# A change to a kernel

A Trainium2 kernel in raw Bass. Each change is traced through the code before it is run; then its result is given, and at the end why.

## The inputs

From the reference program:

~~~python
kernel_name = 'mk_conv_preact_d2_conv_nchw512_r4_0ec2b3'
~~~

The reference program's inputs, by name, type and shape:

~~~text
x: float32 [8, 128, 16, 16]
L0_conv_w_qkv: float32 [384, 128]
L0_conv_w_gate: float32 [4, 128]
L0_conv_b_gate: float32 [4]
L1_conv_W_qkv: float32 [128, 128]
L1_conv_b_qkv: float32 [128]
L1_conv_W_proj: float32 [128, 128]
L1_conv_b_proj: float32 [128]
~~~

## The kernel

This version passes the check below.

~~~python
from contextlib import ExitStack
import concourse.bass as bass
from concourse import mybir
P = 128
B, H, W = 8, 16, 16
N = H * W
DIL = (1, 2, 4, 8)
ND = len(DIL)
CD = P // ND
HEADS = 2
HD = CD // HEADS
KK = 9
PHASES = 2
SLOTS = B // PHASES
QP = N // 4
QR = H // 4
GC = 4
H1 = 4
HD1 = P // H1
PAD = [d if d < 4 else 0 for d in DIL]
ROWS = [H + 2 * p for p in PAD]
EPS = 1e-5
SCALE0 = float(HD) ** -0.5
SCALE1 = float(N) ** -0.5
CENTRE_FIRST = (1, 0, 2)
GB = 2
GROUPS = B // GB
NORM_ON_ACT = (4, 6, 1, 3, 5, 7)
NORM_ON_DVE = (2, 3)
POOL_SUMS = (ND, 2)
RSQRT_AFTER = ((1, 0, 4), (1, 1, 0))
F32 = mybir.dt.float32
ALU = mybir.AluOpType
ACT = mybir.ActivationFunctionType
AX = mybir.AxisListType
W_QKV, W_GATE, W_1T, W_PT, W_B1, W_BP, W_BG, W_END = 0, 384, 388, 516, 644, 645, 646, 650
C_ID, C_GRP, C_RED, C_BLK, C_DIL, C_END = 0, 128, 256, 384, 512, 516
def columns(d, ci):
    co = (ci - 1) * d
    return max(0, -co), min(W, W - co), co
def pieces(s):
    d = DIL[s]
    if PAD[s]:
        return [(3, 0, 1, 0, 0, 0, d, H)]
    return [(1, 1, 0, 0, 0, 0, 0, H), (2, 0, 2, d, -d, 0, d, H - d)]
def row_offsets(s, j):
    if PAD[s]:
        return 0, 3
    return (0 if QR * j >= DIL[s] else 1), (3 if QR * j + DIL[s] < H else 2)
def additions(s):
    pairs = [(3 * ci + 1, 3 * ci + ri) for ci, ri in ((1, 0), (0, 0), (1, 2), (0, 2), (2, 0))]
    pairs += [(4, 1), (7, 8), (4, 7)]
    after = [None, None, 0, 1, None, 3, 4, 6]
    return [(t, a, f) for (t, a), f in zip(pairs, after)]
ADDS = len(additions(0))
ADD_NEEDS = (1, 2, 2, 2, 3, 3, 3, 3)
def valid_rows(s, ri):
    if PAD[s]:
        return 0, H
    ro = (ri - 1) * DIL[s]
    return max(0, -ro), min(H, H - ro)
def view(t, offset, dims, p0=0, parts=P):
    step = t[:].ap[0][0]
    return bass.AP(t, p0 * step + offset, [[step, parts]] + [list(x) for x in dims if x[1] > 1])
def build(nc, x, wpack, consts, selc, out):
    with ExitStack() as ctx:
        def sb(name, shape, dtype=F32):
            return ctx.enter_context(nc.sbuf_tensor(name, shape, dtype))
        def sem(name):
            return ctx.enter_context(nc.semaphore(name))
        xt = sb("xt", [P, B, N])
        xn = sb("xn", [P, B, N])
        wp = sb("wp", [P, W_END])
        cs = sb("cs", [P, C_END])
        sel = sb("sel", [P, 2, ND, P])
        q = sb("q", [P, ND, PHASES, N])
        k = [sb(f"k{s}", [P, PHASES, ROWS[s], W]) for s in range(ND)]
        v = [sb(f"v{s}", [P, PHASES, ROWS[s], W]) for s in range(ND)]
        qk = [sb(f"qk{s}", [P, KK, N]) for s in range(ND)]
        pv = [sb(f"pv{s}", [P, KK, N]) for s in range(ND)]
        acc = sb("acc", [P, PHASES, ND, N])
        shifted = sb("shifted", [P, KK, QP])
        expd = sb("expd", [P, KK, QP])
        prob = sb("prob", [P, PHASES, KK, QP])
        smax = sb("smax", [P, QP])
        ssum = sb("ssum", [P, QP])
        srec = sb("srec", [P, QP])
        sums = sb("sums", [P, B, 2])
        sums1 = sb("sums1", [P, B, 2])
        gst = sb("gst", [P, B, 2])
        gsq = sb("gsq", [P, B])
        gvar = sb("gvar", [P, B])
        mhalf = sb("mhalf", [P, B])
        rstd = sb("rstd", [P, B])
        nbias = sb("nbias", [P, B])
        warm = sb("warm", [P, 1])
        pooled = sb("pooled", [P, B])
        pexp = sb("pexp", [P, PHASES, P])
        glog = sb("glog", [P, PHASES, ND])
        gsh = sb("gsh", [P, PHASES, ND])
        gex = sb("gex", [P, PHASES, ND])
        gpick = sb("gpick", [P, PHASES, ND])
        gmax = sb("gmax", [P, PHASES])
        minus = sb("minus", [P, 1])
        per_n = sb("per_n", [P, 1])
        signs = sb("signs", [P, 2])
        gtwo = sb("gtwo", [P, PHASES, ND // 2])
        gsum = sb("gsum", [P, PHASES])
        grec = sb("grec", [P, PHASES])
        gsel = sb("gsel", [P, PHASES])
        gate = sb("gate", [P, PHASES])
        x1 = sb("x1", [P, B, N])
        xn1 = sb("xn1", [P, GROUPS, GB, N])
        pT = sb("pT", [P, GROUPS, GB * 2, P])
        amax = sb("amax", [P, GROUPS, GB])
        ash = sb("ash", [P, GROUPS, GB, HD1])
        aex = sb("aex", [P, GROUPS, GB, HD1])
        asum = sb("asum", [P, GROUPS, GB])
        arec = sb("arec", [P, GROUPS, GB])
        ablk = sb("ablk", [P, GROUPS, GB, P])
        mT = sb("mT", [P, GROUPS, GB, P])
        p1 = sb("p1", [P, GROUPS, GB, N])
        ps = ctx.enter_context(nc.psum_tensor("ps", [P, 8, 512], F32))
        SC = (4, 6)
        ST = 7
        PROJ_BANKS = (0, 1, 2, 3, 6)
        IDLE_BANK = 5
        BANK = (4, 6, 0, 2)
        Q_IN_PSUM = [(0, s, PHASES - 1) for s in range(2, ND)]
        def q_columns(s):
            return 512 * SC[0] + N * (s % 2)
        x_loaded = [sem(f"x_loaded{i}") for i in range(4)]
        w_loaded = sem("w_loaded")
        c_loaded = sem("c_loaded")
        grp_loaded = sem("grp_loaded")
        sel_zeroed = sem("sel_zeroed")
        sel_loaded = sem("sel_loaded")
        halo_zeroed = sem("halo_zeroed")
        dve_settled = sem("dve_settled")
        cells_set = sem("cells_set")
        sum_ready = sem("sum_ready")
        square_ready = sem("square_ready")
        gstats_ready = sem("gstats_ready")
        nbias_ready = sem("nbias_ready")
        var_ready = sem("var_ready")
        rstd_ready = sem("rstd_ready")
        pool_settled = sem("pool_settled")
        xn_ready = sem("xn_ready")
        xn_act_ready = sem("xn_act_ready")
        pexp_ready = sem("pexp_ready")
        glog_ready = sem("glog_ready")
        gate_ready = sem("gate_ready")
        gshift_ready = sem("gshift_ready")
        gexp_ready = sem("gexp_ready")
        proj_ready = sem("proj_ready")
        proj_copied = sem("proj_copied")
        q_ready = sem("q_ready")
        qk_ready = sem("qk_ready")
        scores_ready = sem("scores_ready")
        shift_ready = sem("shift_ready")
        exp_ready = sem("exp_ready")
        prob_ready = sem("prob_ready")
        spread_ready = sem("spread_ready")
        pv_ready = sem("pv_ready")
        added = sem("added")
        dve_added = sem("dve_added")
        restored = sem("restored")
        xn1_act_ready = sem("xn1_act_ready")
        xn1_ready = sem("xn1_ready")
        pT_ready = sem("pT_ready")
        pT_copied = sem("pT_copied")
        att_ready = sem("att_ready")
        ashift_ready = sem("ashift_ready")
        aexp_ready = sem("aexp_ready")
        ablk_ready = sem("ablk_ready")
        mT_ready = sem("mT_ready")
        mT_copied = sem("mT_copied")
        p1_ready = sem("p1_ready")
        p1_copied = sem("p1_copied")
        fin_ready = sem("fin_ready")
        out_ready = sem("out_ready")
        out_stored = sem("out_stored")
        ident = cs[:, C_ID:C_ID + P]
        def group(g):
            first = PHASES * GB * (g % 2) + g // 2
            return slice(first, first + PHASES * (GB - 1) + 1, PHASES)
        def batch(g, i):
            return group(g).start + PHASES * i
        tiles = []
        for ph in range(PHASES):
            tiles += [(kind, s, ph) for s in range(ND) for kind in (0, 1) if (kind, s, ph) not in Q_IN_PSUM]
            tiles += [(2, s, ph) for s in range(ND)]
        def of_phase(ph):
            return slice(ph, B, PHASES)
        def operands(ph, s, n, target, slot):
            ci, ri = divmod(slot, 3)
            c0, c1, _ = columns(DIL[s], ci)
            r0, r1 = valid_rows(s, ri)
            def rect(t):
                return t.rearrange("p (r c) -> p r c", c=W)[:, r0:r1, c0:c1]
            o = rect(acc[:, ph, s, :] if target == 4 else pv[s][:, target, :])
            a = rect(pv[s][:, 4, :]) if n == 0 and PAD[s] else o
            return o, a, rect(pv[s][:, slot, :])
        block = ctx.enter_context(nc.Block())
        @block.sync
        def _(sp):
            xv = x.rearrange("b c n -> c b n")
            for i in range(4):
                first = B // 2 * (i % 2) + i // 2
                bs = slice(first, first + PHASES + 1, PHASES)
                sp.dma_start(xt[:, bs, :], xv[:, bs, :]).then_inc(x_loaded[i], 16)
            sp.dma_start(wp[:], wpack).then_inc(w_loaded, 16)
            sp.wait_ge(sel_zeroed, 1)
            for j in range(4):
                sp.dma_start(sel[32 * j:32 * j + 32, j % 2, :, :], selc).then_inc(sel_loaded, 16)
            for n in range(B):
                b = batch(n // GB, n % GB)
                sp.wait_ge(out_ready, n + 1)
                sp.dma_start(out[b], x1[:, b, :]).then_inc(out_stored, 16)
            sp.wait_ge(out_stored, 16 * B)
        @block.gpsimd
        def _(pool):
            for cell, value in ((mhalf, -0.5), (minus, -1.0), (per_n, 1.0 / N)):
                nc.gpsimd.memset(cell[:], value).then_inc(cells_set, 1)
            nc.gpsimd.memset(sel[:], 0.0).then_inc(sel_zeroed, 1)
            for s in range(ND):
                if PAD[s]:
                    for t in (k[s], v[s]):
                        for r in (0, PAD[s] + H):
                            last = nc.gpsimd.memset(t[:, :, r:r + PAD[s], :], 0.0)
            last.then_inc(halo_zeroed, 1)
            pool_done = [0]
            def link(ins):
                pool_done[0] += 1
                ins.then_inc(pool_settled, 1)
                pool.wait_ge(pool_settled, pool_done[0])
            pool.wait_ge(cells_set, 3)
            def rsqrt(n, bs):
                pool.wait_ge(var_ready, n + 1)
                nc.gpsimd.tensor_tensor(rstd[:, bs], gvar[:, bs], mhalf[:, bs], ALU.pow).then_inc(rstd_ready, 1)
            for ph in range(PHASES):
                rsqrt(ph, of_phase(ph))
            pool.wait_ge(nbias_ready, PHASES)
            link(nc.gpsimd.tensor_tensor(pooled[:], sums[:, :, 0], view(per_n, 0, [[0, B]]), ALU.mult))
            link(nc.gpsimd.tensor_tensor(pooled[:], pooled[:], rstd[:], ALU.mult))
            link(nc.gpsimd.tensor_tensor(pooled[:], pooled[:], nbias[:], ALU.add))
            for ph in range(PHASES):
                dst = pexp[:, ph, :].rearrange("p (i j h) -> p i j h", j=SLOTS, h=HEADS)
                nc.gpsimd.tensor_copy(dst, view(pooled, ph, [[0, P // (SLOTS * HEADS)], [PHASES, SLOTS], [0, HEADS]])
                                      ).then_inc(pexp_ready, 1)
            pool.wait_ge(gexp_ready, 1)
            pool.wait_ge(c_loaded, 32)
            nc.gpsimd.tensor_tensor(gpick[:], gex[:], view(cs, C_DIL, [[0, PHASES], [1, ND]]), ALU.mult)
            link(nc.gpsimd.tensor_tensor(gtwo[:], gex[:, :, 0:2], gex[:, :, 2:4], ALU.add))
            link(nc.gpsimd.tensor_tensor(gsum[:], gtwo[:, :, 0], gtwo[:, :, 1], ALU.add))
            link(nc.gpsimd.tensor_tensor(grec[:], gsum[:], view(minus, 0, [[0, PHASES]]), ALU.pow))
            link(nc.gpsimd.tensor_tensor(gpick[:, :, 0:2], gpick[:, :, 0:2], gpick[:, :, 2:4], ALU.add))
            link(nc.gpsimd.tensor_tensor(gsel[:], gpick[:, :, 0], gpick[:, :, 1], ALU.add))
            nc.gpsimd.tensor_tensor(gate[:], gsel[:], grec[:], ALU.mult).then_inc(gate_ready, 1)
            base = 0
            for ph in range(PHASES):
                for s in range(POOL_SUMS[ph]):
                    for n, (target, slot, after) in enumerate(additions(s)):
                        chunk = 12 * ph + 3 * s + ADD_NEEDS[n]
                        if n == 0 or ADD_NEEDS[n] > ADD_NEEDS[n - 1]:
                            pool.wait_ge(pv_ready, chunk)
                        if after is not None:
                            pool.wait_ge(added, base + after + 1)
                        o, a, b = operands(ph, s, n, target, slot)
                        nc.gpsimd.tensor_tensor(o, a, b, ALU.add).then_inc(added, 1)
                        if (ph, s, n) in RSQRT_AFTER:
                            g = RSQRT_AFTER.index((ph, s, n))
                            rsqrt(PHASES + g, group(g))
                    base += ADDS
            for g in range(len(RSQRT_AFTER), GROUPS):
                rsqrt(PHASES + g, group(g))
        @block.scalar
        def _(act):
            act.dma_start(cs[:, C_GRP:C_GRP + P], consts[:, C_GRP:C_GRP + P]).then_inc(grp_loaded, 16)
            act.wait_ge(cells_set, 1)
            nc.scalar.activation(warm[:], mhalf[:, 0:1], ACT.Exp)
            def square_sum(n):
                ph, j = divmod(n, SLOTS)
                b = PHASES * j + ph
                act.wait_ge(x_loaded[n // 2], 16)
                nc.scalar.activation(xn1[:, b // GB, b % GB, :], xt[:, b, :], ACT.Square,
                                     accum_out=sums[:, b, 1:2]).then_inc(square_ready, 1)
            def load_consts():
                act.dma_start(cs[:, C_ID:C_ID + P], consts[:, C_ID:C_ID + P]).then_inc(c_loaded, 16)
                act.dma_start(cs[:, C_RED:C_END], consts[:, C_RED:C_END]).then_inc(c_loaded, 16)
            def first_norm(b):
                act.wait_ge(nbias_ready, b % PHASES + 1)
                nc.scalar.activation(xn[:, b, :], xt[:, b, :], ACT.Identity, bias=nbias[:, b:b + 1],
                                     scale=rstd[:, b:b + 1]).then_inc(xn_act_ready, 1)
            def copy_tile(n):
                kind, s, ph = tiles[n]
                if n == 0:
                    act.wait_ge(halo_zeroed, 1)
                act.wait_ge(proj_ready, n + 1)
                src = ps[:, PROJ_BANKS[n % len(PROJ_BANKS)], 0:N]
                if kind == 0:
                    nc.scalar.copy(q[:, s, ph, :], src).then_inc(proj_copied, 1)
                else:
                    dst = (k, v)[kind - 1][s][:, ph, PAD[s]:PAD[s] + H, :]
                    nc.scalar.copy(dst, src.rearrange("p (r c) -> p r c", c=W)).then_inc(proj_copied, 1)
            def gate_exp():
                act.wait_ge(gshift_ready, 1)
                nc.scalar.activation(gex[:], gsh[:], ACT.Exp).then_inc(gexp_ready, 1)
            def softmax_exp(ph):
                act.wait_ge(shift_ready, ph + 1)
                if ph:
                    act.wait_ge(prob_ready, ph)
                nc.scalar.activation(expd[:], shifted[:], ACT.Exp, scale=SCALE0).then_inc(exp_ready, 1)
            def squares(g):
                for i in range(GB):
                    b = batch(g, i)
                    act.wait_ge(sum_ready, B + GB * g + i + 1)
                    nc.scalar.activation(pT[:, g, 2 * i:2 * i + 2, :].rearrange("p t n -> p (t n)"), x1[:, b, :],
                                         ACT.Square, accum_out=sums1[:, b, 1:2]).then_inc(square_ready, 1)
            def norm(g, i):
                act.wait_ge(nbias_ready, PHASES + g + 1)
                b = batch(g, i)
                nc.scalar.activation(xn1[:, g, i, :], x1[:, b, :], ACT.Identity, bias=nbias[:, b:b + 1],
                                     scale=rstd[:, b:b + 1]).then_inc(xn1_act_ready, 1)
            def copy_projection(g, i):
                act.wait_ge(p1_ready, GB * g + i + 1)
                nc.scalar.activation(p1[:, g, i, :], ps[:, BANK[g] + i, 0:N], ACT.Identity,
                                     bias=wp[:, W_B1:W_B1 + 1]).then_inc(p1_copied, 1)
            def copy_pT(g, i):
                act.wait_ge(pT_ready, GB * g + i + 1)
                nc.scalar.copy(pT[:, g, 2 * i:2 * i + 2, :].rearrange("p a n -> p (a n)"),
                               ps[:, BANK[g] + i, 0:N]).then_inc(pT_copied, 1)
            def attention_exp(g):
                act.wait_ge(ashift_ready, g + 1)
                nc.scalar.activation(aex[:, g], ash[:, g], ACT.Exp, scale=SCALE1).then_inc(aexp_ready, 1)
            def copy_fused(g, i):
                act.wait_ge(mT_ready, GB * g + i + 1)
                nc.scalar.copy(mT[:, g, i, :], ps[:, BANK[g] + i, 0:P]).then_inc(mT_copied, 1)
            for n in range(8):
                square_sum(n)
            first_norm(4)
            first_norm(6)
            for n in range(4):
                copy_tile(n)
            first_norm(1)
            first_norm(3)
            copy_tile(4)
            load_consts()
            copy_tile(5)
            copy_tile(6)
            first_norm(5)
            first_norm(7)
            for n in range(7, 11):
                copy_tile(n)
            gate_exp()
            for n in range(11, 18):
                copy_tile(n)
            softmax_exp(0)
            for n in range(18, len(tiles)):
                copy_tile(n)
            softmax_exp(1)
            squares(0)
            squares(1)
            for i in range(2):
                norm(0, i)
            for i in range(2):
                norm(1, i)
            for i in range(2):
                copy_projection(0, i)
            copy_projection(1, 0)
            for i in range(2):
                copy_pT(0, i)
            copy_projection(1, 1)
            for i in range(2):
                copy_pT(1, i)
            attention_exp(0)
            squares(2)
            attention_exp(1)
            copy_fused(0, 0)
            squares(3)
            copy_fused(0, 1)
            copy_fused(1, 0)
            for i in range(2):
                copy_projection(2, i)
            copy_fused(1, 1)
            for i in range(2):
                copy_pT(2, i)
            for i in range(2):
                copy_projection(3, i)
            attention_exp(2)
            for i in range(2):
                copy_pT(3, i)
            copy_fused(2, 0)
            attention_exp(3)
            copy_fused(2, 1)
            for i in range(2):
                copy_fused(3, i)
        @block.vector
        def _(dve):
            settled = [0]
            def link(ins):
                settled[0] += 1
                ins.then_inc(dve_settled, 1)
                dve.wait_ge(dve_settled, settled[0])
            link(nc.vector.memset(signs[:, 0:1], -1.0))
            link(nc.vector.memset(signs[:, 1:2], 1.0))
            t = qk[0][:].rearrange("p (a i) (r c) -> p a (i r) c", i=3, c=W)
            nc.vector.memset(t[:, 0, :, 0:DIL[0]], 0.0)
            link(nc.vector.memset(t[:, 2, :, W - DIL[0]:W], 0.0))
            def norm_variance(n, bs, bank):
                dve.wait_ge(gstats_ready, n + 1)
                count = len(range(B)[bs])
                link(nc.vector.tensor_tensor(gst[:, bs, :], ps[:, bank, 0:2 * count].rearrange("p (b t) -> p b t", t=2),
                                             view(signs, 0, [[0, count], [1, 2]]), ALU.mult))
                link(nc.vector.tensor_tensor(gsq[:, bs], gst[:, bs, 0], gst[:, bs, 0], ALU.mult))
                nc.vector.scalar_tensor_tensor(out=gvar[:, bs], in0=gst[:, bs, 1], scalar=EPS, in1=gsq[:, bs],
                                               op0=ALU.add, op1=ALU.subtract).then_inc(var_ready, 1)
            def norm_bias(n, bs):
                dve.wait_ge(rstd_ready, n + 1)
                nc.vector.tensor_tensor(nbias[:, bs], gst[:, bs, 0], rstd[:, bs], ALU.mult).then_inc(nbias_ready, 1)
            def first_variance(ph):
                norm_variance(ph, of_phase(ph), ST)
            def first_norm_bias(ph):
                norm_bias(ph, of_phase(ph))
            def second_variance(g):
                norm_variance(PHASES + g, group(g), BANK[g])
            def second_norm_bias(g):
                norm_bias(PHASES + g, group(g))
            def channel_sum(n):
                ph, j = divmod(n, SLOTS)
                b = PHASES * j + ph
                dve.wait_ge(x_loaded[n // 2], 16)
                nc.vector.tensor_reduce(sums[:, b, 0:1], xt[:, b, :], AX.X, ALU.add).then_inc(sum_ready, 1)
            def first_norm(b):
                dve.wait_ge(nbias_ready, b % PHASES + 1)
                nc.vector.tensor_scalar(xn[:, b, :], xt[:, b, :], rstd[:, b:b + 1], nbias[:, b:b + 1],
                                        ALU.mult, ALU.add).then_inc(xn_ready, 1)
            def gate_shift():
                dve.wait_ge(glog_ready, 1)
                link(nc.vector.tensor_tensor(glog[:], ps[:, ST, 32:32 + PHASES * ND].rearrange("p (h s) -> p h s", s=ND),
                                             view(wp, W_BG, [[0, PHASES], [1, ND]]), ALU.add))
                link(nc.vector.tensor_reduce(gmax[:], glog[:], AX.X, ALU.max))
                nc.vector.tensor_tensor(gsh[:], glog[:], view(gmax, 0, [[1, PHASES], [0, ND]]),
                                        ALU.subtract).then_inc(gshift_ready, 1)
            def multiply_qk(ph, s, ci):
                if ci == 0:
                    dve.wait_ge(proj_copied, tiles.index((1, s, ph)) + 1)
                if ph and ci == 0:
                    dve.wait_ge(scores_ready, s + 1)
                in_psum = (0, s, ph) in Q_IN_PSUM
                if in_psum and ci == 0:
                    dve.wait_ge(q_ready, len(Q_IN_PSUM))
                c0, c1, co = columns(DIL[s], ci)
                for n, ri, dri, r0, dr, a0, da, rows in pieces(s):
                    o = view(qk[s], (3 * ci + ri) * N + r0 * W + c0, [[dri * N + dr * W, n], [W, rows], [1, c1 - c0]])
                    a = view(ps if in_psum else q, (q_columns(s) if in_psum else (s * PHASES + ph) * N) + r0 * W + c0,
                             [[dr * W, n], [W, rows], [1, c1 - c0]])
                    b = view(k[s], (ph * ROWS[s] + a0) * W + c0 + co, [[da * W, n], [W, rows], [1, c1 - c0]])
                    last = nc.vector.tensor_tensor(o, a, b, ALU.mult)
                if ci == 2:
                    last.then_inc(qk_ready, 1)
            def softmax_shift(ph):
                dve.wait_ge(scores_ready, ND * (ph + 1))
                link(nc.vector.tensor_reduce(smax[:], view(ps, 512 * SC[ph], [[1, QP], [256, 3], [QP, 3]]), AX.XY, ALU.max))
                if ph:
                    dve.wait_ge(exp_ready, ph)
                nc.vector.tensor_tensor(shifted[:].rearrange("p (c r) n -> p c r n", r=3),
                                        view(ps, 512 * SC[ph], [[256, 3], [QP, 3], [1, QP]]),
                                        view(smax, 0, [[0, 3], [0, 3], [1, QP]]), ALU.subtract).then_inc(shift_ready, 1)
            def softmax_divide(ph):
                dve.wait_ge(exp_ready, ph + 1)
                link(nc.vector.tensor_reduce(ssum[:], view(expd, 0, [[1, QP], [QP, KK]]), AX.X, ALU.add))
                link(nc.vector.reciprocal(srec[:], ssum[:]))
                dve.wait_ge(gate_ready, 1)
                nc.vector.scalar_tensor_tensor(out=prob[:, ph, :, :], in0=expd[:], scalar=gate[:, ph:ph + 1],
                                               in1=view(srec, 0, [[0, KK], [1, QP]]), op0=ALU.mult, op1=ALU.mult
                                               ).then_inc(prob_ready, 1)
            def multiply_pv(ph, s, chunk):
                ci = CENTRE_FIRST[chunk]
                c = 12 * ph + 3 * s + chunk
                if chunk == 0:
                    dve.wait_ge(proj_copied, tiles.index((2, s, ph)) + 1)
                dve.wait_ge(spread_ready, c + 1)
                if ph and chunk == 0:
                    dve.wait_ge(added, ADDS * (s + 1))
                c0, c1, co = columns(DIL[s], ci)
                nc_ = c1 - c0
                for n, ri, dri, r0, dr, a0, da, rows in pieces(s):
                    o = view(pv[s], (3 * ci + ri) * N + r0 * W + c0, [[dri * N + dr * W, n], [W, rows], [1, nc_]])
                    if ci == 1 and n == 1:
                        o = view(acc, (ph * ND + s) * N, [[W, rows], [1, nc_]])
                    a = view(ps, 1024 * (c % 2) + 64 * r0 + W * ri + c0, [[W * dri + 64 * dr, n], [64, rows], [1, nc_]])
                    b = view(v[s], (ph * ROWS[s] + a0) * W + c0 + co, [[da * W, n], [W, rows], [1, nc_]])
                    last = nc.vector.tensor_tensor(o, a, b, ALU.mult)
                last.then_inc(pv_ready, 1)
            def add_neighbours(ph, s):
                done = ADDS * (s - POOL_SUMS[ph])
                for n, (target, slot, after) in enumerate(additions(s)):
                    if n == 0 or ADD_NEEDS[n] > ADD_NEEDS[n - 1]:
                        dve.wait_ge(pv_ready, 12 * ph + 3 * s + ADD_NEEDS[n])
                    if after is not None:
                        dve.wait_ge(dve_added, done + after + 1)
                    o, a, b = operands(ph, s, n, target, slot)
                    nc.vector.tensor_tensor(o, a, b, ALU.add).then_inc(dve_added, 1)
            def first_residual(g):
                for i in range(GB):
                    dve.wait_ge(restored, GB * g + i + 1)
                    b = batch(g, i)
                    nc.vector.scalar_tensor_tensor(out=x1[:, b, :], in0=ps[:, BANK[g] + i, 0:N], scalar=1.0,
                                                   in1=xt[:, b, :], op0=ALU.mult, op1=ALU.add,
                                                   accum_out=sums1[:, b, 0:1]).then_inc(sum_ready, 1)
            def attention_shift(g):
                dve.wait_ge(att_ready, g + 1)
                att = ps[:, BANK[g]:BANK[g] + GB, 0:HD1]
                link(nc.vector.tensor_reduce(amax[:, g], att, AX.X, ALU.max))
                nc.vector.tensor_tensor(ash[:, g], att, view(amax, GB * g, [[1, GB], [0, HD1]]),
                                        ALU.subtract).then_inc(ashift_ready, 1)
            def attention_divide(g):
                dve.wait_ge(aexp_ready, g + 1)
                link(nc.vector.tensor_reduce(asum[:, g], aex[:, g], AX.X, ALU.add))
                link(nc.vector.reciprocal(arec[:, g], asum[:, g]))
                for i in range(GB):
                    nc.vector.scalar_tensor_tensor(out=ablk[:, g, i, :].rearrange("p (h e) -> p h e", h=H1),
                                                   in0=view(aex, (GB * g + i) * HD1, [[0, H1], [1, HD1]]),
                                                   scalar=arec[:, g, i:i + 1], in1=view(cs, C_BLK, [[HD1, H1], [1, HD1]]),
                                                   op0=ALU.mult, op1=ALU.mult).then_inc(ablk_ready, 1)
            def second_residual(g, i):
                dve.wait_ge(fin_ready, GB * g + i + 1)
                b = batch(g, i)
                nc.vector.scalar_tensor_tensor(out=x1[:, b, :], in0=ps[:, BANK[g] + i, 0:N],
                                               scalar=wp[:, W_BP:W_BP + 1], in1=x1[:, b, :], op0=ALU.add,
                                               op1=ALU.add).then_inc(out_ready, 1)
            def norm(g, i):
                b = batch(g, i)
                dve.wait_ge(nbias_ready, PHASES + g + 1)
                nc.vector.tensor_scalar(xn1[:, g, i, :], x1[:, b, :], rstd[:, b:b + 1], nbias[:, b:b + 1],
                                        ALU.mult, ALU.add).then_inc(xn1_ready, 1)
            for n in range(5):
                channel_sum(n)
            first_variance(0)
            for n in range(5, 8):
                channel_sum(n)
            first_norm_bias(0)
            first_norm(0)
            first_norm(2)
            first_variance(1)
            first_norm_bias(1)
            for i in range(3):
                multiply_qk(0, 0, i)
            for i in range(3):
                multiply_qk(0, 1, i)
            for i in range(2):
                multiply_qk(0, 2, i)
            gate_shift()
            multiply_qk(0, 2, 2)
            for i in range(3):
                multiply_qk(0, 3, i)
            for i in range(2):
                multiply_qk(1, 0, i)
            softmax_shift(0)
            multiply_qk(1, 0, 2)
            multiply_qk(1, 1, 0)
            softmax_divide(0)
            for i in range(1, 3):
                multiply_qk(1, 1, i)
            multiply_qk(1, 2, 0)
            for i in range(3):
                multiply_pv(0, 0, i)
            for i in range(1, 3):
                multiply_qk(1, 2, i)
            for i in range(2):
                multiply_pv(0, 1, i)
            for i in range(3):
                multiply_qk(1, 3, i)
            multiply_pv(0, 1, 2)
            for i in range(3):
                multiply_pv(0, 2, i)
            softmax_shift(1)
            for i in range(2):
                multiply_pv(0, 3, i)
            softmax_divide(1)
            multiply_pv(0, 3, 2)
            for i in range(3):
                multiply_pv(1, 0, i)
            multiply_pv(1, 1, 0)
            first_residual(0)
            multiply_pv(1, 1, 1)
            second_variance(0)
            first_residual(1)
            multiply_pv(1, 1, 2)
            second_variance(1)
            for i in range(2):
                multiply_pv(1, 2, i)
            second_norm_bias(0)
            second_norm_bias(1)
            multiply_pv(1, 2, 2)
            multiply_pv(1, 3, 0)
            add_neighbours(1, 2)
            for i in range(1, 3):
                multiply_pv(1, 3, i)
            add_neighbours(1, 3)
            attention_shift(0)
            attention_shift(1)
            first_residual(2)
            attention_divide(0)
            first_residual(3)
            second_variance(2)
            attention_divide(1)
            second_norm_bias(2)
            second_variance(3)
            for i in range(2):
                norm(2, i)
            second_norm_bias(3)
            for i in range(2):
                norm(3, i)
            for i in range(2):
                second_residual(0, i)
            attention_shift(2)
            attention_divide(2)
            attention_shift(3)
            second_residual(1, 0)
            attention_divide(3)
            second_residual(1, 1)
            for i in range(2):
                second_residual(2, i)
            for i in range(2):
                second_residual(3, i)
        @block.tensor
        def _(pe):
            def mm(o, w, m, start=True, stop=True):
                return nc.tensor.matmul(o, w, m, start=start, stop=stop)
            def keep_clock(n, bank=IDLE_BANK):
                for _ in range(n):
                    mm(ps[:, bank, 0:P], xt[:, 0, 0:P], xt[:, 0, 0:P])
            def first_stats(ph):
                if ph == 0:
                    pe.wait_ge(grp_loaded, 16)
                else:
                    pe.wait_ge(var_ready, ph)
                pe.wait_ge(sum_ready, SLOTS * (ph + 1))
                pe.wait_ge(square_ready, SLOTS * (ph + 1))
                mm(ps[:, ST, 0:2 * SLOTS].rearrange("p (j t) -> p j t", t=2), cs[:, C_GRP:C_GRP + P],
                   sums[:, of_phase(ph), :]).then_inc(gstats_ready, 1)
            def project(n):
                kind, s, ph = tiles[n]
                if n == 0:
                    pe.wait_ge(w_loaded, 16)
                bank = PROJ_BANKS[n % len(PROJ_BANKS)]
                if n >= len(PROJ_BANKS):
                    pe.wait_ge(proj_copied, n - len(PROJ_BANKS) + 1)
                w0 = W_QKV + P * kind + CD * s
                for j in range(SLOTS):
                    b = PHASES * j + ph
                    if n % (3 * ND) == 0:
                        every = [PHASES * i + h for h in range(PHASES) for i in range(SLOTS)]
                        same = [x for x in every if (x in NORM_ON_ACT) == (b in NORM_ON_ACT)]
                        pe.wait_ge(xn_act_ready if b in NORM_ON_ACT else xn_ready, same.index(b) + 1)
                    last = mm(ps[32 * j:32 * j + 32, bank, 0:N], wp[:, w0:w0 + CD], xn[:, b, :])
                last.then_inc(proj_ready, 1)
            def project_query(s):
                pe.wait_ge(shift_ready, 1)
                for j in range(SLOTS):
                    last = mm(view(ps, q_columns(s), [[1, N]], 32 * j, 32), wp[:, W_QKV + CD * s:W_QKV + CD * s + CD],
                              xn[:, PHASES * j + PHASES - 1, :])
                last.then_inc(q_ready, 1)
            def gate_logits():
                pe.wait_ge(pexp_ready, PHASES)
                pe.wait_ge(var_ready, PHASES)
                for ph in range(PHASES):
                    last = mm(ps[:, ST, 32 + ND * ph:32 + ND * ph + ND], pexp[:, ph, :], wp[:, W_GATE:W_GATE + ND])
                last.then_inc(glog_ready, 1)
            def sum_scores(ph, s):
                if s == 0 and ph:
                    pe.wait_ge(proj_copied, len(tiles))
                    pe.wait_ge(gshift_ready, 1)
                if s == 0 and ph == 0:
                    pe.wait_ge(c_loaded, 32)
                pe.wait_ge(qk_ready, ND * ph + s + 1)
                w = cs[:, C_RED + 32 * s:C_RED + 32 * s + 32]
                for ci, n in ((0, 2), (2, 1)) if s == 0 else ((0, 1), (1, 1), (2, 1)):
                    c0, c1, _ = columns(DIL[s], ci) if s else (0, W, 0)
                    for j in range(4):
                        i0, i1 = row_offsets(s, j)
                        def dims(offset, slot):
                            if s == 0:
                                return [[offset, n], [slot, 3], [1, QP]]
                            return [[slot, i1 - i0], [W, QR], [1, c1 - c0]]
                        o = view(ps, 512 * SC[ph] + 256 * ci + QP * i0 + c0, dims(256, QP), 32 * j, 32)
                        m = view(qk[s], (3 * ci + i0) * N + QP * j + c0, dims(3 * N, N))
                        last = mm(o, w, m, start=(s == 0), stop=(s == ND - 1 and ci > 0))
                last.then_inc(scores_ready, 1)
            def spread(ph, s, chunk):
                ci = CENTRE_FIRST[chunk]
                c = 12 * ph + 3 * s + chunk
                if c % 12 == 0:
                    pe.wait_ge(prob_ready, ph + 1)
                if c == 0:
                    pe.wait_ge(sel_loaded, 64)
                    pe.wait_ge(proj_copied, len(tiles))
                if c >= 2:
                    pe.wait_ge(pv_ready, c - 1)
                c0, c1, _ = columns(DIL[s], ci)
                for j in (0, 2, 1, 3):
                    i0, i1 = row_offsets(s, j)
                    dims = lambda slot, row: [[slot, i1 - i0], [row, QR], [1, c1 - c0]]
                    o = view(ps, 1024 * (c % 2) + 64 * QR * j + W * i0 + c0, dims(W, 64))
                    half = 64 * (j // 2)
                    m = view(prob, (ph * KK + 3 * ci + i0) * QP + c0, dims(QP, W), half, 64)
                    last = mm(o, sel[half:half + 64, j % 2, s, :], m)
                last.then_inc(spread_ready, 1)
            def restore(ph):
                pe.wait_ge(added, ADDS * sum(POOL_SUMS[:ph + 1]))
                if ph == 0:
                    pe.wait_ge(shift_ready, PHASES)
                    pe.wait_ge(qk_ready, ND * PHASES)
                else:
                    pe.wait_ge(dve_added, ADDS * (ND - POOL_SUMS[ph]))
                    pe.wait_ge(pv_ready, 12 * PHASES)
                for s in range(ND):
                    for j in range(SLOTS):
                        rows = slice(32 * j, 32 * j + 32)
                        last = mm(ps[32 * s:32 * s + 32, BANK[2 * ph] + j, 0:N], ident[rows, rows], acc[rows, ph, s, :])
                        if s == ND - 1:
                            last.then_inc(restored, 1)
            def group_stats(g):
                pe.wait_ge(sum_ready, B + GB * (g + 1))
                pe.wait_ge(square_ready, B + GB * (g + 1))
                mm(ps[:, BANK[g], 0:2 * GB].rearrange("p (i t) -> p i t", t=2), cs[:, C_GRP:C_GRP + P],
                   sums1[:, group(g), :]).then_inc(gstats_ready, 1)
            def project_second(g, i):
                if g in NORM_ON_DVE:
                    pe.wait_ge(xn1_ready, GB * (g - NORM_ON_DVE[0]) + i + 1)
                else:
                    pe.wait_ge(xn1_act_ready, GB * g + i + 1)
                mm(ps[:, BANK[g] + i, 0:N], wp[:, W_1T:W_1T + P], xn1[:, g, i, :]).then_inc(p1_ready, 1)
            def transpose(g, i):
                pe.wait_ge(p1_copied, GB * g + i + 1)
                for t in range(2):
                    last = nc.tensor.transpose(ps[:, BANK[g] + i, P * t:P * t + P],
                                               p1[:, g, i, P * t:P * t + P], ident)
                last.then_inc(pT_ready, 1)
            def attention(g):
                for i in range(GB):
                    pe.wait_ge(pT_copied, GB * g + i + 1)
                    for t in range(2):
                        for h in range(H1):
                            w = pT[:, g, 2 * i + t, HD1 * h:HD1 * h + HD1]
                            last = mm(ps[32 * h:32 * h + 32, BANK[g] + i, 0:HD1], w, w,
                                      start=(t == 0), stop=(t == 1))
                last.then_inc(att_ready, 1)
            def fuse(g, i):
                pe.wait_ge(ablk_ready, GB * g + i + 1)
                mm(ps[:, BANK[g] + i, 0:P], ablk[:, g, i, :], wp[:, W_PT:W_PT + P]).then_inc(mT_ready, 1)
            def finish(g, i):
                pe.wait_ge(mT_copied, GB * g + i + 1)
                mm(ps[:, BANK[g] + i, 0:N], mT[:, g, i, :], p1[:, g, i, :]).then_inc(fin_ready, 1)
            pe.wait_ge(x_loaded[0], 16)
            keep_clock(4)
            first_stats(0)
            keep_clock(5)
            first_stats(1)
            for n in range(11):
                project(n)
            gate_logits()
            sum_scores(0, 0)
            project(11)
            project(12)
            sum_scores(0, 1)
            project(13)
            project(14)
            for i in range(2, 4):
                sum_scores(0, i)
            for n in range(15, 18):
                project(n)
            for i in range(2, ND):
                project_query(i)
            for n in range(18, len(tiles)):
                project(n)
            sum_scores(1, 0)
            for i in range(2):
                spread(0, 0, i)
            keep_clock(3)
            spread(0, 0, 2)
            for i in range(2):
                spread(0, 1, i)
            sum_scores(1, 1)
            keep_clock(1)
            spread(0, 1, 2)
            spread(0, 2, 0)
            sum_scores(1, 2)
            keep_clock(1)
            for i in range(1, 3):
                spread(0, 2, i)
            sum_scores(1, 3)
            for i in range(2):
                spread(0, 3, i)
            keep_clock(2)
            spread(0, 3, 2)
            keep_clock(6)
            for i in range(3):
                spread(1, 0, i)
            spread(1, 1, 0)
            restore(0)
            spread(1, 1, 1)
            group_stats(0)
            spread(1, 1, 2)
            group_stats(1)
            for i in range(2):
                spread(1, 2, i)
            keep_clock(2, BANK[1] + 1)
            spread(1, 2, 2)
            keep_clock(1, BANK[1] + 1)
            spread(1, 3, 0)
            for i in range(2):
                project_second(0, i)
            for i in range(2):
                project_second(1, i)
            for i in range(2):
                transpose(0, i)
            for i in range(1, 3):
                spread(1, 3, i)
            transpose(1, 0)
            attention(0)
            transpose(1, 1)
            attention(1)
            pe.wait_ge(pv_ready, 12 * PHASES)
            keep_clock(3, BANK[2])
            restore(1)
            fuse(0, 0)
            group_stats(2)
            finish(0, 0)
            group_stats(3)
            fuse(0, 1)
            for i in range(2):
                fuse(1, i)
            finish(0, 1)
            for i in range(2):
                project_second(2, i)
            project_second(3, 0)
            for i in range(2):
                transpose(2, i)
            project_second(3, 1)
            attention(2)
            for i in range(2):
                transpose(3, i)
            finish(1, 0)
            attention(3)
            for i in range(2):
                fuse(2, i)
            finish(1, 1)
            for i in range(2):
                finish(2, i)
            for i in range(2):
                fuse(3, i)
            for i in range(2):
                finish(3, i)
def kernel(**inputs):
    import numpy as np
    import concourse.bacc as bacc
    from concourse.bass_utils import run_bass_kernel_spmd
    def get(name):
        return np.asarray(inputs[name])
    wpack = np.concatenate([
        get("L0_conv_w_qkv").T, get("L0_conv_w_gate").T, get("L1_conv_W_qkv").T, get("L1_conv_W_proj").T,
        get("L1_conv_b_qkv")[:, None], get("L1_conv_b_proj")[:, None],
        np.broadcast_to(get("L0_conv_b_gate"), (P, ND))], axis=1)
    p = np.arange(P)
    score = np.arange(32)
    head_of = 2 * (p // CD) + p % CD // HD
    reduce_ = np.zeros((P, ND, 32), np.float32)
    for s in range(ND):
        reduce_[p, s, 8 * s + head_of] = 1
    consts = np.concatenate([
        np.eye(P, dtype=np.float32), (p[:, None] // GC == p // GC).astype(np.float32) / (GC * N), reduce_.reshape(P, -1),
        (p[:, None] // HD1 == p // HD1).astype(np.float32),
        (p[:, None] % 32 // 8 == np.arange(ND)).astype(np.float32)], axis=1)
    selc = np.zeros((32, ND, P), np.float32)
    for s in range(ND):
        selc[:, s, :] = score[:, None] == 8 * s + head_of
    arrays = {"x_dram": np.ascontiguousarray(get("x").reshape(B, P, N)),
              "wpack_dram": np.ascontiguousarray(wpack), "consts_dram": np.ascontiguousarray(consts),
              "selc_dram": selc}
    nc = bacc.Bacc("TRN2", target_bir_lowering=False, num_devices=1)
    args = [nc.dram_tensor(n, a.shape, mybir.dt.from_np(a.dtype), kind="ExternalInput").ap() for n, a in arrays.items()]
    out = nc.dram_tensor("out_dram", (B, P, N), F32, kind="ExternalOutput").ap()
    build(nc, *args, out)
    r = run_bass_kernel_spmd(nc, [arrays], core_ids=[0])
    return r.results[0]["out_dram"].reshape(B, P, H, W)
~~~

## The check

Each version is built for the chip and then run in the instruction-level simulator with its race detector on. The run must end, and the outputs must be finite and agree with the reference within bounds. A version can fail by a data race, a semaphore race, a deadlock, NaN or inf, wrong values, a read of memory that it has not written, or a refusal by the build. The simulator fills memory that was never written with NaN and refuses most reads of bytes that still belong to an earlier tile.

## Change 1, to the kernel above

~~~diff
--- before.py
+++ after.py
@@ -34,7 +34,7 @@
 ACT = mybir.ActivationFunctionType
 AX = mybir.AxisListType
 W_QKV, W_GATE, W_1T, W_PT, W_B1, W_BP, W_BG, W_END = 0, 384, 388, 516, 644, 645, 646, 650
-C_ID, C_GRP, C_RED, C_BLK, C_DIL, C_END = 0, 128, 256, 384, 512, 516
+C_ID, C_GRP, C_RED, C_BLK, C_DIL, C_NEG, C_END = 0, 128, 256, 384, 512, 516, 644
 def columns(d, ci):
     co = (ci - 1) * d
     return max(0, -co), min(W, W - co), co
@@ -79,11 +79,9 @@
         qk = [sb(f"qk{s}", [P, KK, N]) for s in range(ND)]
         pv = [sb(f"pv{s}", [P, KK, N]) for s in range(ND)]
         acc = sb("acc", [P, PHASES, ND, N])
-        shifted = sb("shifted", [P, KK, QP])
         expd = sb("expd", [P, KK, QP])
         prob = sb("prob", [P, PHASES, KK, QP])
         smax = sb("smax", [P, QP])
-        ssum = sb("ssum", [P, QP])
         srec = sb("srec", [P, QP])
         sums = sb("sums", [P, B, 2])
         sums1 = sb("sums1", [P, B, 2])
@@ -157,8 +155,10 @@
         q_ready = sem("q_ready")
         qk_ready = sem("qk_ready")
         scores_ready = sem("scores_ready")
+        max_ready = sem("max_ready")
         shift_ready = sem("shift_ready")
         exp_ready = sem("exp_ready")
+        ssum_ready = sem("ssum_ready")
         prob_ready = sem("prob_ready")
         spread_ready = sem("spread_ready")
         pv_ready = sem("pv_ready")
@@ -310,7 +310,8 @@
                 act.wait_ge(shift_ready, ph + 1)
                 if ph:
                     act.wait_ge(prob_ready, ph)
-                nc.scalar.activation(expd[:], shifted[:], ACT.Exp, scale=SCALE0).then_inc(exp_ready, 1)
+                nc.scalar.activation(expd[:].rearrange("p (c r) n -> p c (r n)", r=3),
+                                     view(ps, 512 * SC[ph], [[256, 3], [1, 3 * QP]]), ACT.Exp, scale=SCALE0).then_inc(exp_ready, 1)
             def squares(g):
                 for i in range(GB):
                     b = batch(g, i)
@@ -353,10 +354,10 @@
             for n in range(7, 11):
                 copy_tile(n)
             gate_exp()
-            for n in range(11, 18):
+            for n in range(11, 17):
                 copy_tile(n)
             softmax_exp(0)
-            for n in range(18, len(tiles)):
+            for n in range(17, len(tiles)):
                 copy_tile(n)
             softmax_exp(1)
             squares(0)
@@ -459,18 +460,15 @@
                     last = nc.vector.tensor_tensor(o, a, b, ALU.mult)
                 if ci == 2:
                     last.then_inc(qk_ready, 1)
-            def softmax_shift(ph):
+            def softmax_max(ph):
                 dve.wait_ge(scores_ready, ND * (ph + 1))
-                link(nc.vector.tensor_reduce(smax[:], view(ps, 512 * SC[ph], [[1, QP], [256, 3], [QP, 3]]), AX.XY, ALU.max))
                 if ph:
-                    dve.wait_ge(exp_ready, ph)
-                nc.vector.tensor_tensor(shifted[:].rearrange("p (c r) n -> p c r n", r=3),
-                                        view(ps, 512 * SC[ph], [[256, 3], [QP, 3], [1, QP]]),
-                                        view(smax, 0, [[0, 3], [0, 3], [1, QP]]), ALU.subtract).then_inc(shift_ready, 1)
+                    dve.wait_ge(shift_ready, ph)
+                nc.vector.tensor_reduce(smax[:], view(ps, 512 * SC[ph], [[1, QP], [256, 3], [QP, 3]]), AX.XY,
+                                        ALU.max).then_inc(max_ready, 1)
             def softmax_divide(ph):
-                dve.wait_ge(exp_ready, ph + 1)
-                link(nc.vector.tensor_reduce(ssum[:], view(expd, 0, [[1, QP], [QP, KK]]), AX.X, ALU.add))
-                link(nc.vector.reciprocal(srec[:], ssum[:]))
+                dve.wait_ge(ssum_ready, ph + 1)
+                link(nc.vector.reciprocal(srec[:], ps[:, SC[ph] + 1, 0:QP]))
                 dve.wait_ge(gate_ready, 1)
                 nc.vector.scalar_tensor_tensor(out=prob[:, ph, :, :], in0=expd[:], scalar=gate[:, ph:ph + 1],
                                                in1=view(srec, 0, [[0, KK], [1, QP]]), op0=ALU.mult, op1=ALU.mult
@@ -557,25 +555,24 @@
                 multiply_qk(0, 3, i)
             for i in range(2):
                 multiply_qk(1, 0, i)
-            softmax_shift(0)
+            softmax_max(0)
             multiply_qk(1, 0, 2)
-            multiply_qk(1, 1, 0)
+            for i in range(3):
+                multiply_qk(1, 1, i)
             softmax_divide(0)
-            for i in range(1, 3):
-                multiply_qk(1, 1, i)
-            multiply_qk(1, 2, 0)
+            for i in range(3):
+                multiply_qk(1, 2, i)
             for i in range(3):
                 multiply_pv(0, 0, i)
-            for i in range(1, 3):
-                multiply_qk(1, 2, i)
             for i in range(2):
                 multiply_pv(0, 1, i)
             for i in range(3):
                 multiply_qk(1, 3, i)
             multiply_pv(0, 1, 2)
-            for i in range(3):
+            multiply_pv(0, 2, 0)
+            softmax_max(1)
+            for i in range(1, 3):
                 multiply_pv(0, 2, i)
-            softmax_shift(1)
             for i in range(2):
                 multiply_pv(0, 3, i)
             softmax_divide(1)
@@ -658,7 +655,7 @@
                     last = mm(ps[32 * j:32 * j + 32, bank, 0:N], wp[:, w0:w0 + CD], xn[:, b, :])
                 last.then_inc(proj_ready, 1)
             def project_query(s):
-                pe.wait_ge(shift_ready, 1)
+                pe.wait_ge(exp_ready, 1)
                 for j in range(SLOTS):
                     last = mm(view(ps, q_columns(s), [[1, N]], 32 * j, 32), wp[:, W_QKV + CD * s:W_QKV + CD * s + CD],
                               xn[:, PHASES * j + PHASES - 1, :])
@@ -689,6 +686,17 @@
                         m = view(qk[s], (3 * ci + i0) * N + QP * j + c0, dims(3 * N, N))
                         last = mm(o, w, m, start=(s == 0), stop=(s == ND - 1 and ci > 0))
                 last.then_inc(scores_ready, 1)
+            def shift_scores(ph):
+                pe.wait_ge(max_ready, ph + 1)
+                for first, n in ((0, 2), (2, 1)):
+                    last = nc.tensor.matmul(view(ps, 512 * SC[ph] + 256 * first, [[256, n], [1, 3 * QP]]), cs[:, C_NEG:C_NEG + P],
+                              view(smax, 0, [[0, n], [0, 3], [1, QP]]), start=False, stop=True, skip_group_check=True)
+                last.then_inc(shift_ready, 1)
+            def sum_exponentials(ph):
+                pe.wait_ge(exp_ready, ph + 1)
+                for slot in range(KK):
+                    last = mm(ps[:, SC[ph] + 1, 0:QP], ident, expd[:, slot, :], start=(slot == 0), stop=(slot == KK - 1))
+                last.then_inc(ssum_ready, 1)
             def spread(ph, s, chunk):
                 ci = CENTRE_FIRST[chunk]
                 c = 12 * ph + 3 * s + chunk
@@ -711,7 +719,7 @@
             def restore(ph):
                 pe.wait_ge(added, ADDS * sum(POOL_SUMS[:ph + 1]))
                 if ph == 0:
-                    pe.wait_ge(shift_ready, PHASES)
+                    pe.wait_ge(prob_ready, PHASES)
                     pe.wait_ge(qk_ready, ND * PHASES)
                 else:
                     pe.wait_ge(dve_added, ADDS * (ND - POOL_SUMS[ph]))
@@ -770,11 +778,15 @@
             project(14)
             for i in range(2, 4):
                 sum_scores(0, i)
-            for n in range(15, 18):
+            for n in range(15, 17):
                 project(n)
+            shift_scores(0)
+            for n in range(17, 20):
+                project(n)
+            sum_exponentials(0)
             for i in range(2, ND):
                 project_query(i)
-            for n in range(18, len(tiles)):
+            for n in range(20, len(tiles)):
                 project(n)
             sum_scores(1, 0)
             for i in range(2):
@@ -788,15 +800,15 @@
             spread(0, 1, 2)
             spread(0, 2, 0)
             sum_scores(1, 2)
-            keep_clock(1)
+            sum_scores(1, 3)
+            spread(0, 2, 1)
+            shift_scores(1)
+            spread(0, 2, 2)
+            spread(0, 3, 0)
+            sum_exponentials(1)
             for i in range(1, 3):
-                spread(0, 2, i)
-            sum_scores(1, 3)
-            for i in range(2):
                 spread(0, 3, i)
-            keep_clock(2)
-            spread(0, 3, 2)
-            keep_clock(6)
+            keep_clock(5)
             for i in range(3):
                 spread(1, 0, i)
             spread(1, 1, 0)
@@ -873,7 +885,7 @@
     consts = np.concatenate([
         np.eye(P, dtype=np.float32), (p[:, None] // GC == p // GC).astype(np.float32) / (GC * N), reduce_.reshape(P, -1),
         (p[:, None] // HD1 == p // HD1).astype(np.float32),
-        (p[:, None] % 32 // 8 == np.arange(ND)).astype(np.float32)], axis=1)
+        (p[:, None] % 32 // 8 == np.arange(ND)).astype(np.float32), -np.eye(P, dtype=np.float32)], axis=1)
     selc = np.zeros((32, ND, P), np.float32)
     for s in range(ND):
         selc[:, s, :] = score[:, None] == 8 * s + head_of
~~~

### Trace

1. The hunks, in order.
 - Constants: `C_NEG` = 516 and `C_END` = 644, so `cs` grows by 128 columns.
 - Buffers: `shifted` and `ssum` go. SBUF changes by +512, -2304 and -256 bytes per partition, so it shrinks.
 - Semaphores: `max_ready` and `ssum_ready` are new.
 - ACT `softmax_exp` reads PSUM at `512 * SC[ph]` (banks 4/5, then 6/7). Its place moves from after tile 17 to after tile 16.
 - DVE: `softmax_shift` becomes `softmax_max`. `softmax_divide` takes the reciprocal of `ps[:, SC[ph] + 1, 0:QP]`. The qk/pv order changes.
 - PE: `project_query` waits on `exp_ready`. `shift_scores` and `sum_exponentials` are new. `restore(0)` waits on `prob_ready`. The order changes and some `keep_clock` calls go.
 - Host: `-np.eye(P)` is appended to `consts`.

2. Constants. The host widths are 128+128+128+128+4+128 = 644, and the negative identity starts at 516 = `C_NEG`. `load_consts` copies `C_RED:C_END`, which now ends at 644. `sum_scores(0, 0)` waits `c_loaded` 32 before any `shift_scores`, and `ident` comes with the same two DMAs. `C_DIL` is still 512. Closed.

3. Does `shift_scores` add, or overwrite? It has `start=False`. Per the Trainium skill's PSUM page, a matmul without `first_mm` adds where the bit is set. For ph 0, `sum_scores(0, 0)` has start=True and writes bank 4 columns 0-191 and 256-447, then bank 5 columns 0-191 in a separate matmul, for each j. That covers all four quadrants, and `row_offsets(0, j)` is (0, 3), so every slot is written. No later starting matmul may hit banks 4/5 before the shift. Projections 11-16 use `PROJ_BANKS` 0,1,2,3,6, and no `keep_clock` stands there. For ph 1 (banks 6/7), what follows `sum_scores(1, 0)` is spreads in banks 0-3 and `keep_clock` in bank 5. The bits stay set, so the shift adds.

4. Operands of the shift. For first=0, n=2 the output is [[256,2],[1,192]], 384 columns inside one bank. The moving side is [[0,2],[0,3],[1,64]], also 384. For first=2, n=1 the size-1 dim is dropped: offset 512, 192 columns, against [[0,3],[1,64]]. The element order agrees: slot r, then column. Weight -I is symmetric with K = M = 128, so each partition gets -smax of itself. `smax` is written on all 128 partitions. The dimension structures differ (2x192 against 2x3x64) while the counts agree. Whether the builder demands equal shapes is not printed; the Trainium skill does not say. `skip_group_check=True` addresses the add after an earlier stop. Some build risk remains here.

5. The exponential. The source is [[256,3],[1,192]], the destination `p c (r n)` = [P,3,192], matching. Slot 3c+r sits at 256c+64r, the `sum_scores` layout. ACT may read fp32 PSUM. It waits `shift_ready` ph+1, incremented by the last shift matmul; the skill's TensorE page says matmuls complete in program order, so the earlier one is covered too. The mathematics is exp(scale*(score-max)), as before.

6. Sum of exponentials. Nine matmuls, start at slot 0, stop at slot 8, go to `SC[ph] + 1` columns 0:64: bank 5, then bank 7. Do they destroy scores still being read? They wait `exp_ready` ph+1, and DVE's max read preceded the shift through `max_ready`. Closed. The reciprocal waits `ssum_ready` and reads fp32 PSUM, then `link` orders `srec` for the multiply.

7. Bank 5 is also `IDLE_BANK`. Can `keep_clock` overwrite the denominator or collide with the reciprocal? After `sum_exponentials(0)` PE runs queries (bank 4), projections 20 and 21, `sum_scores(1, 0)` and `spread(0, 0, 0)`. That spread does `pe.wait_ge(prob_ready, ph + 1)`, and prob follows the linked reciprocal. `keep_clock(3)` comes after it. For ph 1 the denominator is in bank 7, while `keep_clock(5)` uses bank 5. Closed by the `prob_ready` wait.

8. Bank 4 reuse. `project_query` overwrites scores of ph 0. ACT was the last reader, and `exp_ready` 1 covers it; DVE's max came before through `max_ready`. `restore(0)` writes banks 4-7. `prob_ready` 2 covers the bank 7 reciprocal and the exp of banks 6/7, and `qk_ready` 8 covers the queries in bank 4. Bank 7's old gate logits are guarded by `gshift_ready` in `sum_scores(1, 0)`.

9. SBUF reuse. `smax` for ph 1 waits `shift_ready` 1, so PE has finished reading it. `expd` for ph 1 waits `prob_ready` 1, reached only after `ssum_ready` 1, so both the PE and DVE reads are over. DVE reads `expd` without waiting on `exp_ready`, but `ssum_ready` follows PE's wait on it. `srec` is rewritten long after the ph 0 multiply, which `prob_ready` 1 -> exp 2 -> `ssum_ready` 2 also orders.

10. Cycle around softmax 0. There are 22 tiles: (0,0,1)=12, (1,0,1)=13, (1,1,1)=15, (1,2,1)=16, (1,3,1)=17. PE projects through 16 and then needs `max_ready` 1. DVE needs scores 4 (already issued) and 14 copies for `multiply_qk(1, 0)`. ACT copies through 16 before its exp, so it supplies them. PE then shifts; projections 17-19 need copies 13, 14, 15, all among the 17 made. `sum_exponentials(0)` needs exp 1, which ACT can do. Projections 20 and 21 need 16 and 17 copies. DVE runs `multiply_qk(1, 1)` (16 copies, scores 2), then divide. `multiply_qk(1, 2)` needs `q_ready` 2, which PE reaches without DVE. No cycle.

11. Middle stretch. `spread(0, 0, 2)` needs pv 1 and `spread(0, 1, 1)` needs pv 3. `sum_scores(1, 1)` needs qk 6, `spread(0, 2, 0)` pv 5, `sum_scores(1, 2)` qk 7. `sum_scores(1, 3)` needs qk 8: DVE gives it after five pv chunks, which needed only spread 5. DVE then does pv chunk 5 and chunk 6 (spread 7, already issued) and waits scores 8, available.

12. End of softmax 1. `spread(0, 2, 1)` needs pv 6, available. The shift needs max 2, available. `spread(0, 2, 2)` needs pv 7 and `spread(0, 3, 0)` pv 8; DVE chunk 7 needs spread 8, already out. `sum_exponentials(1)` needs exp 2, with prob 1 long met. `spread(0, 3, 1)` needs pv 9 and `spread(0, 3, 2)` pv 10; DVE chunks 8 and 9 need spreads 9 and 10. DVE chunk 10 follows spread 11, then divide 1 has `ssum_ready` 2, then chunk 11. `spread(1, 0, 0)` gets prob 2. No hang.

13. Semaphores. `max_ready` rises only on DVE, `shift_ready` and `ssum_ready` only on PE, each in queue order. `dve_settled` counts follow `link`, so removed links leave no stale threshold.

14. Weighing. No race, cycle, stale read or value fault was found. The riskiest new access is the denominator in bank 5, shared with `keep_clock`, closed by the `prob_ready` wait in `spread(0, 0, 0)`. The residual risk is the builder's view of the shift's differing dimension lists. The forecast is a pass.

Verdict before the run: it passes the check (chance of passing: 85 in 100).

### Result

The version passed the check. It also gave the right result on a Trainium2 chip.

## Why change 1 passed

A near version deadlocked:

~~~text
DeadlockException: Deadlock detected!
simulate(): machine quiescent with 21 timeline(s) still parked — deadlock:
  core 0 I-122: parked on SemWait { wait: SyncWait { sync_type: semaphore, id: 137, ant_name: Some("pv_ready"), wait_mode: sem_ge_imm, wait_value: Some(1), wait_reg: None }, receive_overhead_ns: 35 }
  core 0 I-308: parked on SemWait { wait: SyncWait { sync_type: semaphore, id: 126, ant_name: Some("proj_ready"), wait_mode: sem_ge_imm, wait_value: Some(22), wait_reg: None }, receive_overhead_ns: 8 }
[cut]
~~~

From that version to this one:

~~~diff
--- before.py
+++ after.py
@@ -787,5 +787,6 @@
             for i in range(2, ND):
                 project_query(i)
-            project(20)
+            for n in range(20, len(tiles)):
+                project(n)
             sum_scores(1, 0)
             for i in range(2):
~~~

The new PE order splits the second-phase projections around `shift_scores(0)` and `sum_exponentials(0)`, so a tile is easily dropped. The code gives 24 tiles less the 2 in `Q_IN_PSUM`, so `len(tiles)` is 22. The PE issues 0-10, 11-14, 15-16, 17-19 and then `for n in range(20, len(tiles))`, which is 20 and 21.

With only `project(20)`, `proj_ready` stops at 21. ACT's `copy_tile(21)` waits for 22, as the message shows at I-308. `proj_copied` then stops at 21, while `sum_scores(1, 0)` does `pe.wait_ge(proj_copied, len(tiles))`. The PE never reaches `spread(0, 0, 0)`, DVE's first `multiply_pv` has no `spread_ready`, and the wait for `pv_ready` 1 at I-122, likely Pool's first sum, is never met. The rule comes from the code: each `copy_tile(n)` needs a `project(n)`, and later waits count all 22.

The accumulation also holds. By the PSUM skill page, a matmul without `first_mm` adds where the bits are set. `sum_scores` set them, and no starting matmul touches those banks before `shift_scores`. The denominator in bank 5 is read before `keep_clock`, because `spread(0, 0, 0)` waits on `prob_ready`.

The trace in hindsight. The forecast was right. Step 10 decided it: 22 tiles, copies through 16 before the exponential, and projections 20 and 21 needing 16 and 17 copies. It did not quote the wait for all 22 copies in `sum_scores(1, 0)`, on which the near version stalls, but it did count both last projections. Steps 3, 7 and 9 close the accumulation, the shared bank 5 and the reuse of `smax` and `expd`. The open doubt of step 4, whether the builder accepts the shift's unequal dimension lists with equal counts, is settled by the result: this form builds, and gave the right result on the chip.

To carry over. When a producer's loop is split around new work on its queue, add up the pieces against the total that consumers wait for, here `len(tiles)` = 22, and check that each piece's waits can be met where it now stands.
